# A change to a kernel

A Trainium2 kernel in raw Bass. Each change is traced through the code before it is run; then its result is given, and at the end why.

## The inputs

From the reference program:

~~~python
kernel_name = 'mk_decoder_postln_d1_seqx_r4_70ca60'
~~~

The reference program's inputs, by name, type and shape:

~~~text
x: float32 [64, 256, 256]
ctx_1024: float32 [64, 77, 256]
L0_attn_Wq: float32 [256, 256]
L0_attn_bq: float32 [256]
L0_attn_Wk: float32 [256, 256]
L0_attn_bk: float32 [256]
L0_attn_Wv: float32 [256, 256]
L0_attn_bv: float32 [256]
L0_attn_Wp: float32 [256, 256]
L0_attn_bp: float32 [256]
L0_ffn_weight: float32 [256, 256]
~~~

## The kernel

This version passes the check below. Parts that the changes do not touch are left out, as marked.

~~~python
from contextlib import ExitStack
import concourse.bass as bass
from concourse import mybir
F32 = mybir.dt.float32
F32R = mybir.dt.float32r
BF16 = mybir.dt.bfloat16
ALU = mybir.AluOpType
ACT = mybir.ActivationFunctionType
AX = mybir.AxisListType
P = 128
HEADS = 16
DH = 16
QUADS = 4
# ... lines 14 to 22 stand in the diff
    B, S, E = x.shape
    C = ctx_in.shape[1]
    NP = B // PB
    T = S // P
    KT = PB * T
    EC = E // P
    TOK = PB * S
    CP = 80
    SCALE = float(DH) ** -0.5
    assert (T, EC, KT, TOK, HEADS * DH) == (2, 2, 4, 512, E) and 6 * QUADS == SLOTS and NP >= 5
# ... lines 33 to 35 left out
    with ExitStack() as ctx:
        def sb(name, shape, dt=F32):
            return ctx.enter_context(nc.sbuf_tensor(name, shape, dt))
        def bank(name):
            return ctx.enter_context(nc.psum_tensor(name, [P, 512], F32))
        class Signal:
            def __init__(self, name, per, step=1):
                self.sem = ctx.enter_context(nc.semaphore(name))
                self.per, self.step = per, step
            def value(self, pair, k):
                return pair * (self.per * self.step) + k * self.step
        def need(eng, signal, pair, k):
            v = signal.value(pair, k)
            if isinstance(v, int) and v <= 0:
                return
            eng.wait_ge(signal.sem, v)
        def need_apart(eng, signal, pair, k):
            v = signal.value(pair, k)
            if isinstance(v, int):
                return need(eng, signal, pair, k)
            v = eng.to_reg(v)
            eng.wait_ge(cst, CONSTANTS)
            eng.wait_ge(signal.sem, v)
        ps_av, ps_head = bank("ps_av"), bank("ps_head")
        ps_tail, ps_max, ps_st = ([bank(f"{n}{i}") for i in range(2)] for n in ("ps_tail", "ps_max", "ps_st"))
        ident = sb("ident", [P, P])
        ident_b = sb("ident_b", [P, P], BF16)
        causal_b = sb("causal_b", [P, 4, P], BF16)
# ... lines 64 to 66 left out
        zeros = sb("zeros", [P, PB * T * 4])
# ... lines 68 to 71 left out
        bqk = sb("bqk", [P, 2, EC])
        bv_col = sb("bv_col", [P, EC])
        bv_bc = sb("bv_bc", [P, EC, P])
        bp_row = sb("bp_row", [1, E])
        bias_bc = sb("bias_bc", [P, E])
        wf_abs = sb("wf_abs", [P, 1])
        fscale = sb("fscale", [P, 1])
        wf_half = sb("wf_half", [P, 2])
# ... lines 80 to 93 stand in the diff
        ctxT = sb("ctxT", [P, PB * EC, CP])
        y_sb = sb("y_sb", [P, QUADS, PB, S])
        rden = sb("rden", [P, KT, HEADS])
        yn = sb("yn", [P, KT, E])
        ynT_hi = sb("ynT_hi", [P, EC, TOK], F32R)
        ynT_lo = sb("ynT_lo", [P, EC, TOK], F32R)
# ... lines 100 to 107 left out
        h1T = sb("h1T", [P, EC, TOK])
# ... lines 109 to 113 left out
        p2T = sb("p2T", [C, TOK])
        h2 = sb("h2", [P, KT, E])
        h2T_hi = sb("h2T_hi", [P, EC, TOK], F32R)
        h2T_lo = sb("h2T_lo", [P, EC, TOK], F32R)
        o_sb = sb("o_sb", [P, KT, E])
        wf_q, wf_n = h1[:, 0:EC, :], h1[:, EC:2 * EC, :]
        W_IN = 16 * 9
        w_in = Signal("w_in", 1, W_IN)
        x_in = Signal("x_in", 1, 16)
# ... lines 123 to 129 stand in the diff
        mm_max, mm_st, mm_av = Signal("mm_max", SLOTS), Signal("mm_st", SLOTS), Signal("mm_av", 8)
        mm_y, mm_ynT, mm_proj = Signal("mm_y", 4), Signal("mm_ynT", 2), Signal("mm_proj", 2)
        mm_h1T, mm_sc, mm_pT = Signal("mm_h1T", 2), Signal("mm_sc", 1), Signal("mm_pT", 1)
        mm_xav, mm_h2T, mm_ffn = Signal("mm_xav", 2), Signal("mm_h2T", 2), Signal("mm_ffn", 2)
        xT_hi_ok, qk_hi_ok, v_ok = Signal("xT_hi_ok", 2), Signal("qk_hi_ok", 4), Signal("v_ok", 2)
# ... lines 135 to 154 stand in the diff
        block = ctx.enter_context(nc.Block())
        def run(eng, iteration):
            iteration(-1, load=True, head=True)
            iteration(0, load=True, head=True, main=True)
            iteration(1, load=True, head=True, main=True, tail=True)
            iteration(2, load=True, head=True, main=True, tail=True, late=True)
            with eng.Fori(3, NP - 2) as p:
                iteration(p, load=True, head=True, main=True, tail=True, late=True)
            iteration(NP - 2, head=True, main=True, tail=True, late=True)
            iteration(NP - 1, main=True, tail=True, late=True)
            iteration(NP, tail=True, late=True)
            iteration(NP + 1, late=True)
        def max_unit(p, s, main, head):
            if s + LEAD < SLOTS:
# ... lines 169 to 183 stand in the diff
        PROJ_SLOT, PROJ_READ_SLOT = {12: 0, 13: 1}, {12: 0, 13: 1}
        CTXT_SLOT, CTXT_READ_SLOT = 13, 13.5
        STATS_SLOT, POW_SLOT = {13.5: 0, 22: 1, 28.5: 2}, {14: 0, 24: 1, 29: 2}
        NORM_SLOT = {14: (0, 0), 15: (0, 1), 24.5: (1, 0), 25: (1, 1), 30.5: (2, 0), 36.5: (2, 1)}
        H1T_SLOT, H1T_READ_SLOT = 16.5, 16.5
        SCORE_SLOT, SCORE_MAX_SLOT, SOFTMAX_SLOT = 18, 18, 19.5
        PT_SLOT, PT_READ_SLOT, RSUM_SLOT = 20, 20.5, 21
        XAV_SLOT, XAV_READ_SLOT = 22, {22: (0, 1)}
        H2T_SLOT, H2T_HI_SLOT, H2T_LO_SLOT = 26.5, 26.5, 26.5
        FFN_SLOT, FFN_READ_SLOT = {28: 0, 28.5: 1}, {28: 0, 28.5: 1}
# ... lines 194 to 201 stand in the diff
            for i, w in enumerate((wq, wk, wv, wp, wf)):
                sp.dma_start(w_raw[:, i], w.rearrange("(c p) e -> p c e", p=P)).then_inc(w_in.sem, 16)
            with nc.allow_non_contiguous_dma(reason="biases by partition"):
                for i, b in enumerate((bq, bk)):
# ... lines 206 to 221 stand in the diff
                        need_apart(sp, mm_xT, p + 1, 2)
                        sp.dma_start(xt[:, :, :], x_tiles[:, bass.ds((p + 2) * KT, KT), :])\
                            .then_inc(x_in.sem, 16)
                    if s == RES_SLOT and tail:
                        need_apart(sp, z_ok, p - 2, 2)
                        sp.dma_start(xres[:, :, :], x_tiles[:, bass.ds((p - 1) * KT, KT), :])\
                            .then_inc(xres_in.sem, 16)
                        need_apart(sp, mm_xav, p - 2, 2)
                        sp.dma_start(ctx_sb[:, :, :], ctx_rows[:, bass.ds((p - 1) * PB, PB), :])\
                            .then_inc(ctx_landed.sem, 16)
# ... lines 232 to 239 stand in the diff
                        if q < 3 and head:
                            copy_stack(q, i, p + 1)
                    for pair, a in stages(p, s, tail, late):
                        if a == STORE_SLOT:
                            for b in range(PB):
                                need_apart(sp, norm_ok, pair, 5 + b)
                                sp.dma_start(out_tiles[:, bass.ds(pair * KT + T * b, T), :],
                                             o_sb[:, T * b:T * b + T, :]).then_inc(out_done[b].sem, 16)
            run(sp, iteration)
            for b in range(PB):
                sp.wait_ge(out_done[b].sem, 16 * NP)
        @block.gpsimd
        def _(pool):
            pool.memset(ident[:, :], 0.0).then_inc(cst, 1)
            pool.memset(ident_b[:, :], 0.0).then_inc(cst, 1)
            pool.memset(causal_b[:, :, :], 0.0).then_inc(cst, 1)
# ... lines 256 to 258 left out
            pool.memset(zeros[:, :], 0.0).then_inc(cst, 1)
            pool.wait_ge(cst, 7)
            for m in (ident, ident_b):
                pool.affine_select(out=m[:, :], in_=m[:, :], compare_op=ALU.not_equal, fill=1.0, base=0,
                                   pattern=[[-1, P]], channel_multiplier=1).then_inc(cst, 1)
            pool.affine_select(out=causal_b[:, :, :], in_=causal_b[:, :, :], compare_op=ALU.is_ge, fill=NEG,
                               base=0, pattern=[[0, 4], [-1, P]], channel_multiplier=1).then_inc(cst, 1)
            for b in range(PB):
                for t in range(T):
                    k = T * b + t
                    pool.affine_select(out=xmask[:, k, :], in_=xmask[:, k, :], compare_op=ALU.is_ge,
                                       fill=-1.0e9, base=P * t, pattern=[[-1, C]],
                                       channel_multiplier=1).then_inc(cst, 1)
# ... lines 272 to 280 stand in the diff
                                           pattern=[[0, n], [1, P]], channel_multiplier=-1)\
                            .then_inc(sel_ok.sem, 1)
                    unit = max_unit(p, s, main, head)
# ... lines 284 to 295 stand in the diff
                    if s == BIAS_SLOT and tail:
                        need(pool, xres_in, p - 1, 1)
                        if isinstance(p, int) and p == 1:
                            pool.wait_ge(prep_lo, 5)
# ... lines 300 to 312 stand in the diff
                            need(pool, var_ok, pair, ln + 1)
                            pool.tensor_tensor(out=rstd[:, :], in0=vareps[:, :], in1=neg_half[:, :],
                                               op=ALU.pow).then_inc(rstd_ok.sem, 1)
                            need(pool, rstd_ok, pair, ln + 1)
                            pool.tensor_tensor(out=shift[:, :], in0=negmean[:, :], in1=rstd[:, :],
                                               op=ALU.mult).then_inc(shift_ok.sem, 1)
            run(pool, iteration)
        @block.scalar
        def _(act):
            for i in range(5):
                act.wait_ge(prep_mm, i + 2)
                dst = wfT if i == 4 else wT_hi[i]
                act.activation(dst[:, :, :].rearrange("p c e -> p (c e)"), ps_tail[0][:, :] if i % 2 else ps_head[:, :],
                               ACT.Copy).then_inc(prep_hi, 1)
            def normalize(pair, ln, b, dst):
                need(act, shift_ok, pair, ln + 1)
                for k in (T * b, T * b + 1):
                    last = act.activation(dst[:, k, :], zs[ln % 2][:, k, :], ACT.Identity, bias=shift[:, k:k + 1],
                                          scale=rstd[:, k:k + 1])
                last.then_inc(norm_ok.sem, 1)
            def after_attention(pair, a):
# ... lines 334 to 338 left out
                if a == YNT_HI_SLOT:
                    for c in range(EC):
                        need(act, mm_ynT, pair, c + 1)
                        act.activation(ynT_hi[:, c, :], ps_tail[c][:, :], ACT.Copy).then_inc(ynT_hi_ok.sem, 1)
                if a == CTXT_READ_SLOT:
                    need(act, mm_ctxT, pair, 1)
                    act.activation(ctxT[:, :, 0:C],
                                   ps_tail[0][:, 0:PB * EC * CP].rearrange("p (n c) -> p n c", c=CP)[:, :, 0:C],
                                   ACT.Copy).then_inc(ctxT_ok.sem, 1)
                if a == H1T_READ_SLOT:
                    for c in range(EC):
                        need(act, mm_h1T, pair, c + 1)
                        act.activation(h1T[:, c, :], ps_tail[c][:, :], ACT.Copy).then_inc(h1T_ok.sem, 1)
# ... lines 352 to 358 left out
                if a == PT_READ_SLOT:
                    need(act, mm_pT, pair, 1)
                    act.activation(p2T[:, :], ps_tail[1][0:C, :], ACT.Copy).then_inc(p2T_ok.sem, 1)
                if a == H2T_HI_SLOT:
                    for c in range(EC):
                        need(act, mm_h2T, pair, c + 1)
                        act.activation(h2T_hi[:, c, :], ps_tail[c][:, :], ACT.Copy).then_inc(h2T_hi_ok.sem, 1)
            def iteration(p, load=False, head=False, main=False, tail=False, late=False):
                for s in range(SLOTS):
                    if main:
                        q = s // 6
                        need(act, mm_st, p, s + 1)
                        need(act, mm_av, p, 2 * q - 2)
                        act.activation(probs[:, q % 2, s % 6, :], ps_st[s % 2][:, :], ACT.Exp,
                                       scale=SCALE).then_inc(exp_ok.sem, 1)
                    yq = {8: 0, 14: 1, 20: 2, 2: 3}.get(s)
                    if yq is not None and (tail if yq == 3 else main):
# ... lines 376 to 378 left out
                        act.activation(y_sb[:, yq, :, :].rearrange("p b s -> p (b s)"), ps_av[:, :],
                                       ACT.Copy).then_inc(y_ok.sem, 1)
                    if s in MT_SLOT and (main if MT_SLOT[s] else head):
                        q, pair = MT_SLOT[s], p + (MT_SLOT[s] == 0)
                        need(act, mm_mT, pair, q + 1)
                        need(act, mrow_in[(q - 1) % 4], pair - (q == 0), 1)
# ... lines 385 to 396 stand in the diff
                            c = XT_HI_SLOT[t]
                            need(act, mm_xT, p + 1, c + 1)
                            act.activation(xT_hi[:, c, :], ps_head[:, :], ACT.Copy).then_inc(xT_hi_ok.sem, 1)
                        if t in QK_HI_SLOT and head:
                            c, i = QK_HI_SLOT[t]
                            n = 2 * c + i + 1
# ... lines 403 to 409 stand in the diff
                            need(act, mm_v, p, b + 1)
                            need(act, mm_av, p - 1, 7 + b)
                            act.activation(v_ext[:, T * b:T * b + T, :, 0:DH].rearrange("p t h d -> p (t h) d"),
                                           ps_head[:, :].rearrange("p (n d) -> p n d", d=DH),
                                           ACT.Copy).then_inc(v_ok.sem, 1)
            run(act, iteration)
        @block.vector
        def _(dve):
            steps = [0]
            def step(ins):
# ... lines 420 to 427 stand in the diff
            dve.wait_ge(w_in.sem, W_IN)
            step(dve.tensor_reduce(wf_abs[:, :], w_raw[:, 4], axis=AX.XY, op=ALU.add,
                                   apply_absolute_value=True))
            dve.wait_ge(prep_mm, 1)
            step(dve.tensor_scalar(fscale[:, :], ps_av[:, 0:1], 1.0 / (E * E), EPS, ALU.mult, ALU.max))
            for i, half in enumerate((0.5, -0.5)):
# ... lines 434 to 436 left out
            step(dve.tensor_tensor(out=wf_q, in0=wf_q, in1=wf_n, op=ALU.subtract))
            for c in range(EC):
                step(dve.tensor_scalar(bv_bc[:, c, :], ones[:, :], bv_col[:, c:c + 1], None, ALU.mult))
            for i in range(4):
                dve.wait_ge(prep_hi, i + 1)
                dve.tensor_tensor(out=wT_lo[i][:, :, :].rearrange("p c e -> p (c e)"),
                                  in0=ps_tail[0][:, :] if i % 2 else ps_head[:, :],
                                  in1=wT_hi[i][:, :, :].rearrange("p c e -> p (c e)").bitcast(F32),
                                  op=ALU.subtract).then_inc(prep_lo, 1)
            dve.wait_ge(prep_mm, 7)
            dve.tensor_copy(bias_bc[:, :], ps_av[:, 0:E]).then_inc(prep_lo, 1)
            def statistics(pair, ln):
                for b in range(PB):
                    need(dve, z_ok, pair, 2 * ln + 1 + b)
                    for k in (T * b, T * b + 1):
                        last = dve.bn_stats(bnst[:, k, :], zs[ln % 2][:, k, :])
                last.then_inc(stats_ok.sem, 1)
                need_apart(dve, stats_ok, pair, ln + 1)
# ... lines 455 to 458 left out
                dve.tensor_scalar(vareps[:, :], mv[:, :, 1], EPS, None, ALU.add)
                dve.tensor_scalar(negmean[:, :], mv[:, :, 0], -1.0, None, ALU.mult).then_inc(var_ok.sem, 1)
            def after_attention(pair, a):
                if a == H2T_LO_SLOT:
                    for c in range(EC):
                        need(dve, h2T_hi_ok, pair, c + 1)
                        dve.tensor_tensor(out=h2T_lo[:, c, :], in0=ps_tail[c][:, :],
                                          in1=h2T_hi[:, c, :].bitcast(F32), op=ALU.subtract)\
                            .then_inc(h2T_lo_ok.sem, 1)
                if a in FFN_READ_SLOT:
                    b = FFN_READ_SLOT[a]
                    need(dve, mm_ffn, pair, b + 1)
                    for k in (T * b, T * b + 1):
                        last = dve.scalar_tensor_tensor(
                            out=zs[0][:, k, :], in0=ps_tail[b][:, (k % T) * E:(k % T + 1) * E],
                            scalar=fscale[:, 0:1], in1=h2[:, k, :], op0=ALU.mult, op1=ALU.add)
                    last.then_inc(z_ok.sem, 1)
                if a in DIVIDE_SLOT:
                    for k in DIVIDE_SLOT[a]:
                        need(dve, mm_y, pair, k + 1)
                        y3 = ps_tail[k % 2][:, :].rearrange("p (h d) -> p h d", d=HW)
                        dve.reciprocal(rden[:, k, :].unsqueeze(2), y3[:, :, DH:DH + 1])\
                            .then_inc(rden_ok.sem, 1)
                        need(dve, rden_ok, pair, k + 1)
                        dve.tensor_tensor(out=yn[:, k, :].rearrange("p (h d) -> p h d", d=DH),
                                          in0=y3[:, :, 0:DH],
                                          in1=rden[:, k, :].unsqueeze(2).to_broadcast([P, HEADS, DH]),
                                          op=ALU.mult).then_inc(yn_ok.sem, 1)
                if a == YNT_LO_SLOT:
                    for c in range(EC):
                        need(dve, ynT_hi_ok, pair, c + 1)
                        dve.tensor_tensor(out=ynT_lo[:, c, :], in0=ps_tail[c][:, :],
                                          in1=ynT_hi[:, c, :].bitcast(F32), op=ALU.subtract)\
                            .then_inc(ynT_lo_ok.sem, 1)
                if a in PROJ_READ_SLOT:
                    b = PROJ_READ_SLOT[a]
                    need(dve, mm_proj, pair, b + 1)
                    need(dve, xres_ok, pair, 1)
                    need(dve, norm_ok, pair - 1, 6)
                    dve.tensor_tensor(out=zs[0][:, T * b:T * b + T, :].rearrange("p t e -> p (t e)"),
                                      in0=ps_tail[b][:, :],
                                      in1=xres[:, T * b:T * b + T, :].rearrange("p t e -> p (t e)"),
                                      op=ALU.add).then_inc(z_ok.sem, 1)
                if a == SCORE_MAX_SLOT:
                    need(dve, mm_sc, pair, 1)
                    dve.tensor_tensor(out=sc[:, :, :],
                                      in0=ps_tail[0][:, 0:KT * CP].rearrange("p (k c) -> p k c", c=CP)[:, :, 0:C],
                                      in1=xmask[:, :, :], op=ALU.add).then_inc(sc_ok.sem, 1)
                    need(dve, sc_ok, pair, 1)
                    dve.tensor_reduce(nmx[:, :], sc[:, :, :], axis=AX.X, op=ALU.max, negate=True)\
# ... lines 509 to 512 left out
                if a in XAV_READ_SLOT:
                    need(dve, rsum_ok, pair, 1)
                    for b in XAV_READ_SLOT[a]:
                        need(dve, mm_xav, pair, b + 1)
                        for k in (T * b, T * b + 1):
                            last = dve.scalar_tensor_tensor(
                                out=zs[1][:, k, :], in0=ps_tail[b][:, (k % T) * E:(k % T + 1) * E],
                                scalar=rsum[:, k:k + 1], in1=h1[:, k, :], op0=ALU.mult, op1=ALU.add)
                        last.then_inc(z_ok.sem, 1)
                if a in STATS_SLOT:
                    statistics(pair, STATS_SLOT[a])
            def iteration(p, load=False, head=False, main=False, tail=False, late=False):
                for s in range(SLOTS):
# ... lines 526 to 543 stand in the diff
                        if t in XT_LO_SLOT and head:
                            c = XT_LO_SLOT[t]
                            need(dve, xT_hi_ok, p + 1, c + 1)
# ... lines 547 to 563 stand in the diff
            def three_passes(dst, st_hi, st_lo, mv_hi, mv_lo, chunks):
                n = 0
                for c in range(chunks):
                    for a, m in ((st_hi, mv_hi), (st_hi, mv_lo), (st_lo, mv_hi)):
                        last = pe.matmul(dst, a(c), m(c), start=(n == 0), stop=(n == 3 * chunks - 1))
                        n += 1
                return last
            pe.wait_ge(cst, 9)
            pe.wait_ge(vcst, 4)
            pe.matmul(ps_av[:, 0:1], ones[:, :], wf_abs[:, :], start=True, stop=True).then_inc(prep_mm, 1)
            pe.wait_ge(w_in.sem, W_IN)
            def transpose_weights(i, src):
                dst = ps_tail[0] if i % 2 else ps_head
# ... lines 577 to 585 left out
            pe.wait_ge(vcst, 12)
            pe.wait_ge(prep_lo, 4)
            transpose_weights(4, wf_q)
            n = 0
            for c in range(EC):
                for part in (wT_hi[3], wT_lo[3]):
                    pe.matmul(ps_av[:, 0:E], bv_bc[:, c, :], part[:, c, :].bitcast(F32), start=(n == 0), stop=False)
                    n += 1
            pe.matmul(ps_av[:, 0:E], ones[0:1, :], bp_row[:, :], start=False, stop=True).then_inc(prep_mm, 1)
            pe.wait_ge(prep_hi, 5)
            pe.wait_ge(prep_lo, 5)
            def after_attention(pair, a):
                if a in FFN_SLOT:
                    b = FFN_SLOT[a]
                    need(pe, h2T_lo_ok, pair, 2)
                    for t in range(T):
                        tok = slice((T * b + t) * P, (T * b + t + 1) * P)
                        n = 0
                        for c in range(EC):
                            for part in (h2T_hi, h2T_lo):
# ... lines 606 to 609 left out
                if a in HEADS_SLOT:
                    for k in HEADS_SLOT[a]:
                        b, t = k // T, k % T
# ... lines 613 to 618 left out
                        for q in range(QUADS):
# ... lines 620 to 629 left out
                if a in PROJ_SLOT:
                    b = PROJ_SLOT[a]
                    need(pe, ynT_lo_ok, pair, 2)
                    for t in range(T):
                        tok = slice((T * b + t) * P, (T * b + t + 1) * P)
# ... lines 635 to 638 left out
                if a == CTXT_SLOT:
                    need(pe, ctx_landed, pair, 1)
                    need(pe, z_ok, pair, 1)
                    for b in range(PB):
# ... lines 643 to 655 left out
                if a == SCORE_SLOT:
                    need(pe, h1T_ok, pair, 2)
                    for k in range(KT):
                        for c in range(EC):
                            last = pe.matmul(ps_tail[0][:, k * CP:k * CP + C], h1T[:, c, k * P:(k + 1) * P],
                                             ctxT[:, (k // T) * EC + c, 0:C], start=(c == 0), stop=(c == EC - 1))
# ... lines 662 to 667 left out
                if a == XAV_SLOT:
                    need(pe, p2T_ok, pair, 1)
                    for b in range(PB):
                        for t in range(T):
                            k = T * b + t
                            last = pe.matmul(ps_tail[b][:, t * E:(t + 1) * E], p2T[:, k * P:(k + 1) * P],
                                             ctx_sb[:, b, :], start=True, stop=True)
                        last.then_inc(mm_xav.sem, 1)
                if a == H2T_SLOT:
                    need(pe, norm_ok, pair, 4)
                    for c in range(EC):
                        for k in range(KT):
# ... lines 680 to 740 stand in the diff
                                                 tile_position=(0, HW * j))
                        last.then_inc(mm_av.sem, 1)
                    if s in MT_SLOT and (main if MT_SLOT[s] else head):
                        q, pair = MT_SLOT[s], p + (MT_SLOT[s] == 0)
                        need(pe, negmax_ok, pair, q + 1)
                        need(pe, y_ok, pair, q - 1)
                        for b in range(PB):
# ... lines 748 to 754 stand in the diff
                            after_attention(pair, a)
                        if t in XT_SLOT and head:
                            c = XT_SLOT[t]
                            if c == 0:
                                need(pe, x_in, p + 1, 1)
                                need(pe, v_ok, p, 2)
                            else:
                                need(pe, xT_lo_ok, p + 1, 1)
                            for k in range(KT):
                                last = pe.transpose(ps_head[:, k * P:(k + 1) * P], xt[:, k, c * P:(c + 1) * P],
                                                    ident[:, :])
                            last.then_inc(mm_xT.sem, 1)
                        if t in QK_SLOT and head:
                            c, i = QK_SLOT[t]
                            n = 2 * c + i + 1
# ... lines 770 to 776 stand in the diff
                                         lambda k: xT_hi[:, k, :], lambda k: xT_lo[:, k, :], EC)\
                                .then_inc(mm_qk.sem, 1)
# ... lines 779 to 785 stand in the diff
                                tok = slice((T * b + tile) * P, (T * b + tile + 1) * P)
                                last = three_passes(ps_head[:, tile * E:(tile + 1) * E],
                                                    lambda c: xT_hi[:, c, tok], lambda c: xT_lo[:, c, tok],
                                                    lambda c: wT_hi[2][:, c, :], lambda c: wT_lo[2][:, c, :], EC)
                            last.then_inc(mm_v.sem, 1)
# ... lines 791 to 809 left out
~~~

## The check

Each version is built for the chip and then run in the instruction-level simulator with its race detector on. The run must end, and the outputs must be finite and agree with the reference within bounds. A version can fail by a data race, a semaphore race, a deadlock, NaN or inf, wrong values, a read of memory that it has not written, or a refusal by the build. The simulator fills memory that was never written with NaN and refuses most reads of bytes that still belong to an earlier tile.

## Change 1, to the kernel above

~~~diff
--- before.py
+++ after.py
@@ -14,9 +14,11 @@
 PB = 2
 SLOTS = 24
 HW = 32
-NPARTS = 6
+NPARTS = 3
 KROWS = NPARTS * DH
-LEAD = 10
+HALF = P // 2
+PAIRS_H = HEADS // 2
+LEAD = 11
 NEG = -1.0e30
 EPS = 1e-5
 def decoder_layer(nc, x, ctx_in, wq, bq, wk, bk, wv, bv, wp, bp, wf, out):
@@ -80,14 +82,13 @@
         xt = sb("xt", [P, KT, E])
         xT_hi = sb("xT_hi", [P, EC, TOK], F32R)
         xT_lo = sb("xT_lo", [P, EC, TOK], F32R)
-        parts = [sb(f"parts{i}", [P, EC, NPARTS, TOK], BF16) for i in range(2)]
-        rest = sb("rest", [P, 2, TOK])
-        stack = [sb(f"stack{i}", [P, HEADS, TOK], BF16) for i in range(2)]
+        parts = [sb(f"parts{i}", [P, EC, NPARTS, TOK], F32R) for i in range(2)]
+        stack = [sb(f"stack{i}", [P, PAIRS_H, TOK]) for i in range(2)]
+        ones_t = sb("ones_t", [P, TOK])
         v_ext = sb("v_ext", [P, KT, HEADS, HW])
-        rowmax = sb("rowmax", [P, 2, PB, T, 4])
-        rowmax2 = sb("rowmax2", [P, 2, PB, 4])
-        negmax = sb("negmax", [P, PB, T, 2, 4], BF16)
-        negmax_t = sb("negmax_t", [8, TOK], BF16)
+        rowmax = sb("rowmax", [P, 2, PB, T, 2, 2])
+        negmax = sb("negmax", [P, PB, T, 2, 2, 2], BF16)
+        negmax_t = sb("negmax_t", [8, TOK])
         probs = sb("probs", [P, 2, 6, 512])
         xres = sb("xres", [P, KT, E])
         ctx_sb = sb("ctx_sb", [C, PB, E])
@@ -123,7 +124,7 @@
         xres_in = Signal("xres_in", 1, 16)
         ctx_landed = Signal("ctx_landed", 1, 16)
         stack_in = [[Signal(f"{n}_stack_in{q}", 4, 16) for n in "qk"] for q in range(QUADS)]
-        mrow_in = [Signal(f"mrow_in{q}", 1, 16) for q in range(QUADS)]
+        mrow_in = [Signal(f"mrow_in{q}", 2, 16) for q in range(QUADS)]
         out_done = [Signal(f"out_done{b}", 1, 16) for b in range(PB)]
         mm_xT, mm_qk, mm_v = Signal("mm_xT", 2), Signal("mm_qk", 4), Signal("mm_v", 2)
         mm_mT, mm_ctxT = Signal("mm_mT", 4), Signal("mm_ctxT", 1)
@@ -135,20 +136,21 @@
         ctxT_ok, exp_ok, y_ok = Signal("ctxT_ok", 1), Signal("exp_ok", SLOTS), Signal("y_ok", 4)
         ynT_hi_ok, h1T_ok = Signal("ynT_hi_ok", 2), Signal("h1T_ok", 2)
         p2_ok, p2T_ok, h2T_hi_ok = Signal("p2_ok", 1), Signal("p2T_ok", 1), Signal("h2T_hi_ok", 2)
-        mid_ok, mT_ok = Signal("mid_ok", 4), Signal("mT_ok", 4)
-        xT_lo_ok, rest_ok, copies_ok = Signal("xT_lo_ok", 2), Signal("rest_ok", 4), Signal("copies_ok", 4)
-        max_ok, max2_ok = Signal("max_ok", SLOTS), Signal("max2_ok", 4)
+        mT_ok = Signal("mT_ok", 4)
+        xT_lo_ok, qk_lo_ok = Signal("xT_lo_ok", 2), Signal("qk_lo_ok", 4)
+        max_ok = Signal("max_ok", SLOTS)
         rden_ok, yn_ok, ynT_lo_ok = Signal("rden_ok", 4), Signal("yn_ok", 4), Signal("ynT_lo_ok", 2)
         z_ok, stats_ok, mv_ok = Signal("z_ok", 6), Signal("stats_ok", 3), Signal("mv_ok", 3)
         var_ok, norm_ok = Signal("var_ok", 3), Signal("norm_ok", 6)
         sc_ok, nmx_ok, rsum_ok = Signal("sc_ok", 1), Signal("nmx_ok", 1), Signal("rsum_ok", 1)
         h2T_lo_ok = Signal("h2T_lo_ok", 2)
         neghi_ok, negmax_ok = Signal("neghi_ok", 4), Signal("negmax_ok", 4)
-        sel_ok, low_ok, xres_ok = Signal("sel_ok", SLOTS), Signal("low_ok", 4), Signal("xres_ok", 1)
+        sel_ok, dup_ok, xres_ok = Signal("sel_ok", SLOTS), Signal("dup_ok", 4), Signal("xres_ok", 1)
         rstd_ok, shift_ok = Signal("rstd_ok", 3), Signal("shift_ok", 3)
         cst = ctx.enter_context(nc.semaphore("cst"))
         CONSTANTS = 10 + KT
         vcst = ctx.enter_context(nc.semaphore("vcst"))
+        ones_in = ctx.enter_context(nc.semaphore("ones_in"))
         prep_mm = ctx.enter_context(nc.semaphore("prep_mm"))
         prep_hi = ctx.enter_context(nc.semaphore("prep_hi"))
         prep_lo = ctx.enter_context(nc.semaphore("prep_lo"))
@@ -169,15 +171,14 @@
                 return (p, s + LEAD) if main else None
             return (p + 1, s + LEAD - SLOTS) if head else None
         MT_SLOT = {21: 0, 3: 1, 9: 2, 15: 3}
-        STACK_SLOT = {0: ((3, 1),), 3: ((3, 0),), 9: ((0, 0),), 11: ((0, 1),),
-                      14: ((1, 0),), 16: ((1, 1),), 19: ((2, 0),), 21: ((2, 1),)}
+        STACK_SLOT = {0: ((3, 1),), 2: ((3, 0),), 8: ((0, 0),), 10: ((0, 1),),
+                      13: ((1, 0),), 14: ((1, 1),), 19: ((2, 0),), 20: ((2, 1),)}
         X_SLOT, RES_SLOT, BIAS_SLOT = 4, 2, 3
         XT_SLOT, XT_HI_SLOT, XT_LO_SLOT = {3: 0, 4: 1}, {3.5: 0, 4: 1}, {3.5: 0, 4: 1}
         QK_SLOT = {5: (0, 0), 7.5: (0, 1), 14.5: (1, 0), 16: (1, 1)}
         QK_HI_SLOT = {5: (0, 0), 7.5: (0, 1), 14.5: (1, 0), 16: (1, 1)}
-        QK_REST_SLOT = {5.5: (0, 0), 8: (0, 1), 14.5: (1, 0), 16.5: (1, 1)}
-        QK_MID_SLOT = {6.5: (0, 0), 8.5: (0, 1), 16: (1, 0), 18.5: (1, 1)}
-        QK_LOW_SLOT = {7: (0, 0), 10: (0, 1), 17: (1, 0), 20: (1, 1)}
+        QK_LO_SLOT = {5.5: (0, 0), 8: (0, 1), 14.5: (1, 0), 16.5: (1, 1)}
+        QK_DUP_SLOT = {6: (0, 0), 8: (0, 1), 15: (1, 0), 17: (1, 1)}
         V_SLOT, V_READ_SLOT = {0: 0, 1.5: 1}, {0: 0, 2.5: 1}
         HEADS_SLOT, DIVIDE_SLOT = {6: (0, 1), 8: (2, 3)}, {6.5: (0, 1), 8.5: (2, 3)}
         YNT_SLOT, YNT_HI_SLOT, YNT_LO_SLOT = 10.5, 10.5, 10.5
@@ -194,8 +195,12 @@
         STORE_SLOT = 39
         def stages(p, s, tail, late):
             return [(p - 2, s + SLOTS)] * late + [(p - 1, s)] * tail
-        HI, HI_COPIES = (0, 2), (slice(1, 3), slice(3, 5))
-        MID, MIDS, LOW = (3, 0), (slice(3, 6, 2), slice(0, 6, 5)), (4, 1)
+        HI, DUP, LO = 0, (1, 2), (2, 1)
+        def scores_unit(n):
+            v = n % 6
+            return n // 6, v, v % 2
+        def rows(r, n):
+            return slice(HALF * r, HALF * r + n)
         @block.sync
         def _(sp):
             sp.dma_start(xt[:, :, :], x_tiles[:, 0:KT, :]).then_inc(x_in.sem, 16)
@@ -206,16 +211,20 @@
                     sp.dma_start(bqk[:, i, :], b.rearrange("(c p) -> p c", p=P)).then_inc(w_in.sem, 16)
                 sp.dma_start(bv_col[:, :], bv.rearrange("(c p) -> p c", p=P)).then_inc(w_in.sem, 16)
             sp.dma_start(bp_row[:, :], bp.rearrange("(a e) -> a e", a=1)).then_inc(w_in.sem, 16)
+            sp.wait_ge(vcst, 1)
+            for r in range(2):
+                sp.dma_start(stack[1][HALF * r + KROWS:HALF * r + KROWS + 2, :, :],
+                             ones_t[0:2 * PAIRS_H, :]).then_inc(ones_in, 16)
             def copy_stack(q, i, pair):
                 c = q // 2
-                need_apart(sp, copies_ok, pair, 2 * c + i + 1)
-                need_apart(sp, low_ok, pair, 2 * c + i + 1)
+                need_apart(sp, qk_lo_ok, pair, 2 * c + i + 1)
+                need_apart(sp, dup_ok, pair, 2 * c + i + 1)
                 need_apart(sp, mm_st, pair - 1, 6 * q + 6)
                 for j in range(4):
                     h = 4 * q + j
-                    r = h % 8
-                    sp.dma_start(stack[i][0:KROWS, h, :], parts[i][DH * r:DH * r + DH, c, :, :])\
-                        .then_inc(stack_in[q][i].sem, 16)
+                    at = DH * (h % 8)
+                    sp.dma_start(stack[i][rows(h % 2, KROWS), h // 2, :],
+                                 parts[i][at:at + DH, c, :, :].bitcast(F32)).then_inc(stack_in[q][i].sem, 16)
             def iteration(p, load=False, head=False, main=False, tail=False, late=False):
                 for s in range(SLOTS):
                     if s == X_SLOT and load:
@@ -232,8 +241,9 @@
                     if s in MT_SLOT and (main if MT_SLOT[s] else head):
                         q, pair = MT_SLOT[s], p + (MT_SLOT[s] == 0)
                         need_apart(sp, mT_ok, pair, q + 1)
-                        sp.dma_start(stack[0][KROWS:KROWS + 2, 4 * q:4 * q + 4, :], negmax_t[:, :])\
-                            .then_inc(mrow_in[q].sem, 16)
+                        for r in range(2):
+                            sp.dma_start(stack[0][HALF * r + KROWS:HALF * r + KROWS + 2, 2 * q:2 * q + 2, :],
+                                         negmax_t[4 * r:4 * r + 4, :]).then_inc(mrow_in[q].sem, 16)
                     for q, i in STACK_SLOT.get(s, ()):
                         if q == 3 and main:
                             copy_stack(q, i, p)
@@ -272,9 +282,9 @@
             def iteration(p, load=False, head=False, main=False, tail=False, late=False):
                 for s in range(SLOTS):
                     if main:
-                        q, u = s // 6, s % 3
-                        buf = probs[:, q % 2, s % 6, :]
-                        n, w = (4, P) if u == 2 else (2, S)
+                        q, v, _ = scores_unit(s)
+                        buf = probs[:, q % 2, v, :]
+                        n, w = (4, P) if v >= 4 else (2, S)
                         part = buf.rearrange("p (j c) -> p j c", c=w)[:, :, 0:P]
                         need_apart(pool, exp_ok, p, s + 1)
                         pool.affine_select(out=part, in_=part, compare_op=ALU.is_ge, fill=0.0, base=0,
@@ -284,12 +294,11 @@
                     if unit and unit[1] % 6 == 5:
                         pair, n = unit
                         q = n // 6
-                        m = rowmax[:, q % 2]
-                        need(pool, max2_ok, pair, q + 1)
+                        need(pool, max_ok, pair, n + 1)
                         need(pool, mm_mT, pair, q)
-                        mx = m.rearrange("p b t j -> p (b t) j")
-                        hi, lo = (negmax[:, :, :, i, :].rearrange("p b t j -> p (b t) j") for i in range(2))
-                        pool.tensor_tensor(out=hi, in0=mx, in1=zeros[:, :].rearrange("p (k j) -> p k j", j=4),
+                        mx = rowmax[:, q % 2].rearrange("p b t r j -> p (b t) r j")
+                        hi, lo = (negmax[:, :, :, :, i, :].rearrange("p b t r j -> p (b t) r j") for i in range(2))
+                        pool.tensor_tensor(out=hi, in0=mx, in1=zeros[:, :].rearrange("p (k r j) -> p k r j", r=2, j=2),
                                            op=ALU.add).then_inc(neghi_ok.sem, 1)
                         need(pool, neghi_ok, pair, q + 1)
                         pool.tensor_tensor(out=lo, in0=mx, in1=hi, op=ALU.subtract).then_inc(negmax_ok.sem, 1)
@@ -300,13 +309,11 @@
                         pool.tensor_tensor(out=xres[:, :, :], in0=xres[:, :, :],
                                            in1=bias_bc[:, :].unsqueeze(1).to_broadcast([P, KT, E]),
                                            op=ALU.add).then_inc(xres_ok.sem, 1)
-                    if s in QK_LOW_SLOT and head:
-                        c, i = QK_LOW_SLOT[s]
-                        n = 2 * c + i + 1
-                        need(pool, mid_ok, p + 1, n)
-                        pool.tensor_tensor(out=parts[i][:, c, LOW[i], :], in0=rest[:, i, :],
-                                           in1=parts[i][:, c, MID[i], :], op=ALU.subtract)\
-                            .then_inc(low_ok.sem, 1)
+                    if s in QK_DUP_SLOT and head:
+                        c, i = QK_DUP_SLOT[s]
+                        need_apart(pool, qk_hi_ok, p + 1, 2 * c + i + 1)
+                        pool.tensor_copy(parts[i][:, c, DUP[i], :], parts[i][:, c, HI, :].bitcast(F32))\
+                            .then_inc(dup_ok.sem, 1)
                     for pair, a in stages(p, s, tail, late):
                         if a in POW_SLOT:
                             ln = POW_SLOT[a]
@@ -385,12 +392,6 @@
                         act.activation(negmax_t[:, :], ps_av[:, :].bitcast(BF16)[0:8, 0:TOK], ACT.Copy)\
                             .then_inc(mT_ok.sem, 1)
                     for t in (s, s + 0.5):
-                        if t in QK_MID_SLOT and head:
-                            c, i = QK_MID_SLOT[t]
-                            n = 2 * c + i + 1
-                            need(act, rest_ok, p + 1, n)
-                            act.activation(parts[i][:, c, MIDS[i], :], rest[:, i:i + 1, :].to_broadcast([P, 2, TOK]),
-                                           ACT.Copy).then_inc(mid_ok.sem, 1)
                         for pair, a in stages(p, t, tail, late):
                             after_attention(pair, a)
                         if t in XT_HI_SLOT and head:
@@ -403,7 +404,7 @@
                             need(act, mm_qk, p + 1, n)
                             for q in (2 * c, 2 * c + 1):
                                 need(act, stack_in[q][i], p, 4)
-                            act.activation(parts[i][:, c, HI[i], :], ps_head[:, :], ACT.Identity,
+                            act.activation(parts[i][:, c, HI, :], ps_head[:, :], ACT.Identity,
                                            bias=bqk[:, i, c:c + 1]).then_inc(qk_hi_ok.sem, 1)
                         if t in V_READ_SLOT and main:
                             b = V_READ_SLOT[t]
@@ -420,8 +421,8 @@
                 steps[0] += 1
                 ins.then_inc(vcst, 1)
                 dve.wait_ge(vcst, steps[0])
+            dve.memset(ones_t[:, :], 1.0).then_inc(vcst, 1)
             dve.memset(v_ext[:, :, :, :], 0.0).then_inc(vcst, 1)
-            dve.memset(stack[1][KROWS:KROWS + 2, :, :], 1.0).then_inc(vcst, 1)
             steps[0] = 2
             dve.wait_ge(vcst, 2)
             step(dve.memset(v_ext[:, :, :, DH:DH + 1], 1.0))
@@ -526,18 +527,18 @@
                     unit = max_unit(p, s, main, head)
                     if unit:
                         pair, n = unit
-                        q, b, u = n // 6, n // 3 % 2, n % 3
+                        q, v, r = scores_unit(n)
                         need(dve, mm_max, pair, n + 1)
                         if n % 6 == 0:
                             need(dve, negmax_ok, pair, q - 1)
-                        dve.tensor_reduce(rowmax2[:, q % 2, b, :] if u == 2 else rowmax[:, q % 2, b, u, :],
-                                          ps_max[n % 2][:, :].rearrange("p (j c) -> p j c", c=P),
-                                          axis=AX.X, op=ALU.max, negate=True).then_inc(max_ok.sem, 1)
-                        if n % 6 == 5:
-                            need(dve, max_ok, pair, n + 1)
-                            m = rowmax[:, q % 2, :, 1, :]
-                            dve.tensor_tensor(out=m, in0=m, in1=rowmax2[:, q % 2], op=ALU.min)\
-                                .then_inc(max2_ok.sem, 1)
+                        if v < 4:
+                            dve.tensor_reduce(rowmax[:, q % 2, v // 2, 1, r, :],
+                                              ps_max[n % 2][:, :].rearrange("p (j c) -> p j c", c=S),
+                                              axis=AX.X, op=ALU.max, negate=True).then_inc(max_ok.sem, 1)
+                        else:
+                            dve.tensor_reduce(rowmax[:, q % 2, :, 0, r, :],
+                                              ps_max[n % 2][:, :].rearrange("p (b j c) -> p b j c", j=2, c=P),
+                                              axis=AX.X, op=ALU.max, negate=True).then_inc(max_ok.sem, 1)
                     for t in (s, s + 0.5):
                         for pair, a in stages(p, t, tail, late):
                             after_attention(pair, a)
@@ -547,17 +548,13 @@
                             dve.tensor_tensor(out=xT_lo[:, c, :], in0=ps_head[:, :],
                                               in1=xT_hi[:, c, :].bitcast(F32), op=ALU.subtract)\
                                 .then_inc(xT_lo_ok.sem, 1)
-                        if t in QK_REST_SLOT and head:
-                            c, i = QK_REST_SLOT[t]
-                            n = 2 * c + i + 1
-                            need(dve, qk_hi_ok, p + 1, n)
-                            need(dve, low_ok, p + 1, n - 2)
-                            dve.scalar_tensor_tensor(out=rest[:, i, :], in0=ps_head[:, :], scalar=bqk[:, i, c:c + 1],
-                                                     in1=parts[i][:, c, HI[i], :], op0=ALU.add, op1=ALU.subtract)\
-                                .then_inc(rest_ok.sem, 1)
-                            dve.tensor_copy(parts[i][:, c, HI_COPIES[i], :],
-                                            parts[i][:, c, HI[i]:HI[i] + 1, :].to_broadcast([P, 2, TOK]))\
-                                .then_inc(copies_ok.sem, 1)
+                        if t in QK_LO_SLOT and head:
+                            c, i = QK_LO_SLOT[t]
+                            need(dve, qk_hi_ok, p + 1, 2 * c + i + 1)
+                            dve.scalar_tensor_tensor(out=parts[i][:, c, LO[i], :], in0=ps_head[:, :],
+                                                     scalar=bqk[:, i, c:c + 1],
+                                                     in1=parts[i][:, c, HI, :].bitcast(F32),
+                                                     op0=ALU.add, op1=ALU.subtract).then_inc(qk_lo_ok.sem, 1)
             run(dve, iteration)
         @block.tensor
         def _(pe):
@@ -680,61 +677,83 @@
                             last = pe.transpose(ps_tail[c][:, k * P:(k + 1) * P], h2[:, k, c * P:(c + 1) * P],
                                                 ident[:, :])
                         last.then_inc(mm_h2T.sem, 1)
+            def pieces(n):
+                return 2 if n % 6 < 4 else 4
+            def block(n, k, wide):
+                q, v, r = scores_unit(n)
+                b, j = (v // 2, k) if v < 4 else (k // 2, k % 2)
+                return 2 * q + j, S * b, slice(S * k, S * k + S) if v < 4 else slice(P * k, P * k + P)
+            def scores_piece(n, k):
+                _, v, r = scores_unit(n)
+                g, t0, at = block(n, k, v < 4)
+                keys = slice(t0, t0 + P) if v < 4 else slice(t0 + P, t0 + S)
+                queries = slice(t0, t0 + S) if v < 4 else slice(t0 + P, t0 + S)
+                return pe.matmul(ps_st[n % 2][:, at], stack[1][rows(r, KROWS + 2), g, keys].bitcast(F32R),
+                                 stack[0][rows(r, KROWS + 2), g, queries].bitcast(F32R), start=True, stop=True)
+            def mask_max(n):
+                bank = ps_max[n % 2][:, :]
+                if n % 6 < 4:
+                    pe.matmul(bank.rearrange("p (j c) -> p j c", c=S)[:, :, P:S], ident_b[:, :], causal_b[:, 0:2, :],
+                              start=True, stop=False, skip_group_check=True)
+                else:
+                    pe.matmul(bank, ident_b[:, :], causal_b[:, :, :].rearrange("p j c -> p (j c)"),
+                              start=True, stop=False, skip_group_check=True)
+            def max_piece(n, k):
+                _, v, r = scores_unit(n)
+                g, t0, at = block(n, k, v < 4)
+                queries = slice(t0 + P, t0 + S) if v < 4 else slice(t0, t0 + P)
+                keys = slice(t0, t0 + S) if v < 4 else slice(t0, t0 + P)
+                bank = ps_max[n % 2]
+                if v < 4:
+                    return split_max(bank, at, r, g, queries, keys)
+                return pe.matmul(bank[:, at], stack[0][rows(r, KROWS), g, queries].bitcast(F32R),
+                                 stack[1][rows(r, KROWS), g, keys].bitcast(F32R), start=False, stop=True,
+                                 skip_group_check=True)
+            def split_max(bank, at, r, g, queries, keys):
+                return pe.matmul(bank[:, at], stack[0][rows(r, KROWS), g, queries].bitcast(F32R),
+                                 stack[1][rows(r, KROWS), g, keys].bitcast(F32R), start=False, stop=True,
+                                 skip_group_check=True)
             def iteration(p, load=False, head=False, main=False, tail=False, late=False):
                 for s in range(SLOTS):
+                    unit = max_unit(p, s, main, head)
                     if main:
-                        q, b, u = s // 6, s // 3 % 2, s % 3
                         if s % 6 == 0:
-                            need(pe, mrow_in[q], p, 1)
+                            need(pe, mrow_in[s // 6], p, 2)
                         need(pe, exp_ok, p, s - 1)
-                        t0 = b * S
-                        for j in (range(4) if u == 2 else range(2 * u, 2 * u + 2)):
-                            h = 4 * q + j
-                            if u == 2:
-                                keys, queries, at = slice(t0 + P, t0 + S), slice(t0 + P, t0 + S), P * j
-                            else:
-                                keys, queries, at = slice(t0, t0 + P), slice(t0, t0 + S), S * (j % 2)
-                            last = pe.matmul(ps_st[s % 2][:, at:at + queries.stop - queries.start],
-                                             stack[1][0:KROWS + 2, h, keys], stack[0][0:KROWS + 2, h, queries],
-                                             start=True, stop=True)
-                        last.then_inc(mm_st.sem, 1)
-                    unit = max_unit(p, s, main, head)
                     if unit:
-                        pair, n = unit
-                        q, b, u = n // 6, n // 3 % 2, n % 3
-                        if n % 6 == 0:
+                        if unit[1] % 6 == 0:
                             for i in range(2):
-                                need(pe, stack_in[q][i], pair, 4)
-                        need(pe, max_ok, pair, n - 1)
-                        t0 = b * S
-                        queries = slice(t0, t0 + P) if u == 0 else slice(t0 + P, t0 + S)
-                        keys = slice(t0 + P, t0 + S) if u == 2 else slice(t0, t0 + P)
-                        if u != 1:
-                            pe.matmul(ps_max[n % 2][:, :], ident_b[:, :],
-                                      causal_b[:, :, :].rearrange("p j c -> p (j c)"), start=True, stop=False)
-                        for j in range(4):
-                            h = 4 * q + j
-                            last = pe.matmul(ps_max[n % 2][:, P * j:P * j + P], stack[0][0:KROWS, h, queries],
-                                             stack[1][0:KROWS, h, keys], start=(u == 1), stop=(u == 1 or j == 3))
-                        last.then_inc(mm_max.sem, 1)
-                    av = {5: (0, 0), 8: (0, 1), 11: (1, 0), 14: (1, 1), 17: (2, 0), 20: (2, 1), 23: (3, 0),
+                                need(pe, stack_in[unit[1] // 6][i], unit[0], 4)
+                        need(pe, max_ok, unit[0], unit[1] - 1)
+                        mask_max(unit[1])
+                    for k in range(4):
+                        if main and k < pieces(s):
+                            last = scores_piece(s, k)
+                            if k == pieces(s) - 1:
+                                last.then_inc(mm_st.sem, 1)
+                        if unit and k < pieces(unit[1]):
+                            last = max_piece(unit[1], k)
+                            if k == pieces(unit[1]) - 1:
+                                last.then_inc(mm_max.sem, 1)
+                    av = {7: (0, 0), 8: (0, 1), 13: (1, 0), 14: (1, 1), 19: (2, 0), 20: (2, 1), 1: (3, 0),
                           2: (3, 1)}.get(s)
-                    if av and (tail if s == 2 else main):
+                    if av and (tail if s <= 2 else main):
                         q, b = av
-                        pair = p - (s == 2)
-                        need(pe, sel_ok, pair, 6 * q + 3 * b + 3)
+                        pair = p - (s <= 2)
+                        need(pe, sel_ok, pair, 6 * q + 6)
                         if q == 0:
                             need(pe, v_ok, pair, b + 1)
                         if b == 0:
                             need(pe, y_ok, pair, q)
-                            if q < 3 or head:
+                            if q < 3 or main:
                                 need(pe, mT_ok, pair, q + 2)
                         for kb in range(T):
                             for j in range(4):
                                 if kb == 0:
-                                    pr = probs[:, q % 2, 3 * b + j // 2, S * (j % 2):S * (j % 2) + S]
+                                    pr = probs[:, q % 2, 2 * b + j % 2, S * (j // 2):S * (j // 2) + S]
                                 else:
-                                    pr = probs[:, q % 2, 3 * b + 2, P * j:P * j + P]
+                                    at = P * (2 * b + j // 2)
+                                    pr = probs[:, q % 2, 4 + j % 2, at:at + P]
                                 last = pe.matmul(ps_av[HW * j:HW * j + HW, b * S + kb * P:b * S + S],
                                                  v_ext[:, T * b + kb, 4 * q + j, :], pr,
                                                  start=(kb == 0), stop=(kb == 1), skip_group_check=True,
@@ -748,7 +767,7 @@
                             for t in range(T):
                                 at = (T * b + t) * P
                                 last = pe.transpose(ps_av[:, :].bitcast(BF16)[0:8, at:at + P],
-                                                    negmax[:, b, t, :, :].rearrange("p i j -> p (i j)"), ident_b[:, :])
+                                                    negmax[:, b, t].rearrange("p r i j -> p (r i j)"), ident_b[:, :])
                         last.then_inc(mm_mT.sem, 1)
                     for t in (s, s + 0.5):
                         for pair, a in stages(p, t, tail, late):
@@ -770,7 +789,7 @@
                             if n == 1:
                                 need(pe, xT_lo_ok, p + 1, 2)
                             else:
-                                need(pe, rest_ok, p + 1, n - 1)
+                                need(pe, qk_lo_ok, p + 1, n - 1)
                             out_c = slice(c * P, (c + 1) * P)
                             three_passes(ps_head[:, :],
                                          lambda k: wT_hi[i][:, k, out_c], lambda k: wT_lo[i][:, k, out_c],
@@ -779,7 +798,7 @@
                         if t in V_SLOT and main:
                             b = V_SLOT[t]
                             if b == 0:
-                                need(pe, rest_ok, p, 4)
+                                need(pe, qk_lo_ok, p, 4)
                             else:
                                 need(pe, v_ok, p, 1)
                             for tile in range(T):
~~~

### Trace

**Step 1. The diff in order.**
- Constants: NPARTS 6→3 (KROWS 96→48), HALF=64, PAIRS_H=8, LEAD 10→11.
- - Buffers: `parts` becomes F32R, `stack` F32 with 8 pair columns, `ones_t` is new, `rest` and `rowmax2` go, `rowmax` and `negmax` are reshaped, and `negmax_t` becomes F32.
- Signals: `mrow_in` per 2; `qk_lo_ok` and `dup_ok` replace `rest_ok`, `copies_ok`, `mid_ok`, `low_ok`; `max2_ok` goes; `ones_in` is new.
- Tables: STACK_SLOT moves, QK_LO_SLOT and QK_DUP_SLOT are new, and helpers `scores_unit` and `rows` appear.
- SP: two DMAs put ones into `stack[1]`, copies go by row half, and there are two mrow DMAs.
- Pool: select widths, negmax layout, duplicate copy.
- ACT: the mid step goes and HI is a scalar.
- DVE: `ones_t` memset replaces the `stack[1]` memset, two reduce shapes, a low part.
- PE: scores and max pieces interleave, and AV slots move.

**Step 2. Space.** `parts` was 2·2·6·512·2 = 24576 bytes and is 2·2·3·512·4 = 24576. `stack` stays at 32768. `rest` frees 4096, `ones_t` adds 2048 and `negmax_t` adds 1024. The total does not grow.

**Step 3. Stack layout.** Head h goes to rows 64·(h%2)..+48, column h//2. Parts for q are (hi, hi, lo) and for k (hi, lo, hi), since HI=0, DUP=(1,2), LO=(2,1). The row products give hi·hi + hi·lo + lo·hi. Row order d·3+part is the same on both sides. Values agree.

**Step 4. Row maxima.** In unit n, v<4 gives b=v//2 and r=v%2, with two pieces of 256 keys for query tile 1. DVE writes `rowmax[:, q % 2, v // 2, 1, r, :]`, two values. For v≥4 four pieces of 128 are ordered (b, j), and DVE writes `[:, :, 0, r, :]`. The transposed row is 4r+2i+j, so `negmax_t[4r:4r+4]` fills 2 rows × 2 columns of `stack[0]`. Sizes 4·512 match.

**Step 5. Do the max pieces accumulate correctly?** For v<4 `mask_max` writes columns 128–255 and 384–511 with start=True, which clears the bank's bits. Piece 0 with start=False overwrites 0–127 and adds on 128–255; piece 1 does likewise. For v≥4 the mask covers all 512. This matches the written-bit rule of the Trainium skill's PSUM page. Scores pieces use `ps_st`, a different bank.

**Step 6. `mrow_in` with per=2.** ACT keeps `need(act, mrow_in[(q - 1) % 4], pair - (q == 0), 1)`, now 32·pair+16, only half of two DMAs that read `negmax_t`. Can ACT overwrite `negmax_t` early? ACT also waits `mm_mT` for q. PE issues that transpose at slot 3, 9, 15 or 21, after slot 0, 6, 12 or 18, where it passed `need(pe, mrow_in[s // 6], p, 2)`. For q=1 at slot 3 PE already saw both increments of `mrow_in[0]`. For q=0 of pair p+1 at slot 21, slot 18 waited for `mrow_in[3]`. The short wait is covered through PE.

**Step 7. `parts` and `ps_head`.** ACT's HI write waits for `stack_in[q][i]` of pair p, 4, for both quads, so old copies are finished. DUP and LO wait for `qk_hi_ok`, and SP waits for both `qk_lo_ok` and `dup_ok`. PE's next QK waits for `qk_lo_ok` n−1 and V waits for 4. The removed `low_ok` wait guarded `rest`, which is gone.

**Step 8. LEAD 11 and stack reuse.** Units of quad 0 for pair p+1 start at slot 13, and copies are at 8 and 10. Quad 1 starts at 19 (copies 13, 14), quad 2 at slot 1 (copies 19, 20), quad 3 at 7 (copies 0, 2). Each copy waits for `mm_st` of pair−1, 6q+6, issued at slots 5, 11, 17, 23. In iteration −1 those counts are nonpositive. Negmax for q=0 is made at slot 18, before MT slot 21. No cycle arises here.

**Step 9. AV moves.** AV (0,0) at 7 waits for `sel_ok` 6, from slot 5. Exp at slot 12 needs `mm_av` 2, from slots 7 and 8. AV (3,0) moves to slot 1, while ACT's V read at slot 0 waits for `mm_av` p−1, 7. Does PE need ACT's later work before that AV? At slot 1 it needs `exp_ok` p, 0, quad 2's `stack_in`, `max_ok` for an earlier unit, `sel_ok` 24, `y_ok` 3 and `mT_ok` pair p's first, all issued earlier. V tile 1 at 1.5 comes after it. At p=NP `main` is false, so the absent `mT_ok` is not requested. Probs indices 2b+j%2 and 4+j%2 match the units.

**Step 10. Max counters on the pool.** `need(pool, max_ok, pair, n + 1)` covers all six reduces. DVE reuse of `rowmax[q%2]` waits for `negmax_ok` q−1, the quad two back. This closes.

**Step 11. The ones rows.** Formerly DVE's memset of `stack[1][KROWS:KROWS + 2]` incremented `vcst`, and PE's `wait_ge(vcst, 4)` ordered it. Now the bytes are written by two SP DMAs after `sp.wait_ge(vcst, 1)`, each `.then_inc(ones_in, 16)`. The source is safe, since the `ones_t` memset is DVE's first increment. The reader is `scores_piece`, with `stack[1][rows(r, KROWS + 2), g, keys]`, rows 48–49 and 112–113, first at p=0, s=0.

Which wait orders the writes before that read? Before it PE waits for `cst` 9, `vcst` 4 and 12, `w_in`, `prep_hi`, `prep_lo`, `x_in`, `xT_lo_ok`, `qk_lo_ok`, `stack_in`, `max_ok`, `negmax_ok` and `mrow_in`. `ones_in` is a new name, and its only uses in the diff are its declaration and the increment; unchanged lines cannot hold it. No engine waits for 32.

**Step 12. Could a later DMA's semaphore cover it?** PE does wait for `stack_in` and `mrow_in` from later SP DMAs. The Trainium skill's DMA page says completion is not FIFO per issuing engine, that a later DMA's count says nothing about all of an earlier one's engines, and that only the completion semaphore orders. The `stack_in` transfers write other rows and bring no dependency on the ones DMAs. The accesses to `stack[1]` rows 48–49 and 112–113 stay unordered.

**Step 13. Operand legality.** F32R views of K=50 at partitions 0 and 64 start on allowed row tiles. Whether the builder objects to F32R views of DMA-filled F32 memory is not stated by the Trainium skill. The copied parts were written as F32R.

**Step 14. Weighing.** Layout, accumulation and slot order hold up. The missing wait on `ones_in` is present on every schedule as an unordered write and read. In practice the DMA likely lands long before slot 0 of pair 0, so values would be right and a race report is the expected failure. The remaining doubt is whether the detector orders DMAs of one queue.

Verdict before the run: it fails with a data race (chance of passing: 15 in 100).

### Result

The version failed with a semaphore race.

~~~text
SemaphoreRace: The program ends on core 0 but no engine of the core is ordered after these semaphore increments. Wait for each on core 0 before the program ends (a plain Pool drain also waits for Pool's own DMAs):
  semaphore $171 ones_in: SP (I-63) (incremented it to 16), SP (I-64) (incremented it to 32)
~~~

## Trying a fix

Step 11 found it: SP's two DMAs of the ones rows, I-63 and I-64, raise `ones_in` to 16 and 32, and nothing waits. A repair must give PE, the only reader of those rows, a wait for 32 before its first iteration.

~~~diff
--- before.py
+++ after.py
@@ -592,4 +592,5 @@
             pe.wait_ge(prep_hi, 5)
             pe.wait_ge(prep_lo, 5)
+            pe.wait_ge(ones_in, 32)
             def after_attention(pair, a):
                 if a in FFN_SLOT:
~~~

The count 32 is the full sum of both DMAs, so PE is ordered after both before any `scores_piece`. SP issues them after only `vcst` 1, DVE's first memset, so no cycle through PE arises. No buffer grows. The remaining risk is a second fault that the report at the program's end hid. A pass is likely. Chance of passing: 88 in 100.

The patched version passed the check.

The run confirms that the wait clears the report and that no second fault stood behind it; the patched version was not run on a chip. The patch cures the fault: both increments are awaited before the first read. The demand in the try that PE wait before its first iteration was too strict: iteration −1 on PE reads none of the ones rows, so the wait could stand just before iteration 0 instead (not run). The message itself asks only that some engine of the core be ordered after both increments before the program ends; the place on PE also orders the reads. ACT's half count on `mrow_in` stands unchanged in the passing version.

## Why change 1 failed

The rule that decides the case comes from the message: some engine must be ordered after each DMA's increment before the program ends. SP's closing waits are for `out_done`, so they do not supply it. Before the change the rows were filled by a DVE memset counted in `vcst`, and both DVE and PE waited for `vcst`.

Chip harm is unclear. The Trainium skill's DMA page gives the completion semaphore as the author's ordering. It also says a semaphore write lands after all earlier writes of its engine. By its divisor rule the ones DMAs likely use engines 0 and 1, and each `stack_in` copy (16 and 48 rows) likely uses all 16. PE's full `stack_in` wait would then cover the rows (not run).

The trace in hindsight. Step 11 found the cause, but step 14 picked the wrong class, "a race report is the expected failure", meaning data. It never asked what an increment that nobody awaits means in itself. The check lists a semaphore race beside a data race, and the two increments had no wait on any schedule.

Step 12 overreached with "bring no dependency on the ones DMAs". The warning it cites concerns a later DMA on fewer engines than the earlier one. The printed shapes point the other way: 2 destination rows for the ones, 16 source and 48 destination rows for each copy. The strongly ordered increment on shared engines may therefore cover the ones writes. The result names no data race.

Step 13's open doubt is settled for the build: the patched version keeps the same F32R views and passed.

To carry over. When a change moves an initialisation from an engine to a DMA with a new semaphore, search for a wait on that name. If none exists, and no engine is otherwise ordered after the increment before the program ends (the message names a Pool drain for Pool's own DMAs), the increment is itself a failure of this check, apart from any question about the data read.
